# A change to a kernel

A Trainium2 kernel in raw Bass. Each change is traced through the code before it is run; then its result is given, and at the end why.

## The inputs

From the reference program:

~~~python
kernel_name = 'mk_adaln_d1_jaxref_r4_6a21e9'
~~~

The reference program's inputs, by name, type and shape:

~~~text
L0_attn_x: float32 [8, 512, 256]
L0_attn_wq: float32 [256, 256]
L0_attn_bq: float32 [256]
L0_attn_wk: float32 [256, 256]
L0_attn_bk: float32 [256]
L0_attn_wv: float32 [256, 256]
L0_attn_bv: float32 [256]
L0_attn_wo: float32 [256, 256]
L0_attn_bo: float32 [256]
L0_ffn_shared_up: float32 [2, 128, 256]
L0_ffn_shared_down: float32 [2, 256, 128]
L0_ffn_routed_up: float32 [16, 128, 256]
L0_ffn_routed_down: float32 [16, 256, 128]
L0_ffn_router_w: float32 [16, 256]
L0_c: float32 [8, 256]
L0_wmod: float32 [256, 1536]
~~~

## The kernel

This version passes the check below. Parts that the changes do not touch are left out, as marked.

~~~python
import concourse.bass as bass
from concourse import mybir
from contextlib import ExitStack
F32 = mybir.dt.float32
F16 = mybir.dt.float16
U32 = mybir.dt.uint32
I32 = mybir.dt.int32
ALU = mybir.AluOpType
ACT = mybir.ActivationFunctionType
AX = mybir.AxisListType
B, S, D = 8, 512, 256
H, DH = 16, 16
E, NSH, NEX = 128, 2, 18
NR, TOPK = NEX - NSH, 4
P = 128
TT = S // P
DC = D // P
G, GH = 4, 4
U = GH * TT
NGELU = 3
VW = DH + 1
NW, WL = 8, 2 * DC * NEX * E // 8
NST = 3
VROW = 2 * -(-(H * VW + P // 4 - VW) // 2)
EPS = 1e-5
SCALE = DH ** -0.5
MINGATE = 0.25
SETS = [0, 5, 10, 14, 18]
SETLEN = 5
NG = B * G
V_KINDS = ("max", "maxT", "oT", "wo", "v", "logit", "gateT")
R_KINDS = ("exp", "onT", "h1T", "qk", "h2T", "up")
AUG = (16 * 14, 16 * 12)
F_KINDS = ("onT", "h1T", "qk", "h2T")
NV, NRB = 3, 3
PER = {"max": 64, "maxT": 4, "exp": 64, "oT": 4, "onT": 2, "wo": 2, "v": 2, "logit": 1, "gateT": 1,
       "h1T": 2, "qk": 4, "h2T": 2, "up": NEX, "pv": 16, "down": NEX * TT}
FIRST, LIGHT = -1, 6
BESIDE = {
    ("stats1", 0): (-5, 2.9), ("rows1", 0): (-5, 8.9), ("x_pre", 0): (-6, 8.9),
    ("h1T", 0): (-4, 1.2), ("h1T", 1): (-4, 1.3),
    ("qk", 0): (-4, 14.9), ("qk", 1): (-3, 3.2), ("qk", 2): (-3, 15.2), ("qk", 3): (-2, 3.2),
    ("v", 0): (-1, 5.9), ("v", 1): (-1, 9.9),
    ("oT", 0): (4, 3.2), ("oT", 1): (4, 5.2), ("oT", 2): (4, 5.9), ("oT", 3): (4, 7.2),
    ("onT", 0): (4, 9.2), ("onT", 1): (4, 9.9), ("wo", 0): (4, 13.9), ("wo", 1): (4, 16),
    ("stats2", 0): (4, 18), ("rows2", 0): (4, 20), ("h2T", 0): (5, 5.2), ("h2T", 1): (5, 7.2),
    ("logit", 0): (5, 11.2), ("top8", 0): (5, 13.2), ("idx8", 0): (5, 13.9), ("hit", 0): (5, 15.2), ("chosen", 0): (5, 16),
    ("e16", 0): (6, 0), ("esum", 0): (6, 1.2), ("einv", 0): (6, 1.9), ("gates", 0): (6, 3.2), ("gateT", 0): (6, 5.9),
    ("final", 0): (10, 16), ("xg", 0): (3, 7.9),
    ("qk_out", 0): (-4, 16), ("qk_out", 1): (-3, 3.9), ("no_max", 0): (-3, 4.2), ("qk_in", 0): (-3, 5.2), ("qk_in", 1): (-3, 7.9),
    ("qk_out", 2): (-2, 0), ("qk_out", 3): (-2, 5.2), ("qk_in", 2): (-2, 6), ("qk_in", 3): (-2, 11.2),
    ("gates_out", 0): (6, 7.2), ("gates_in", 0): (6, 7.9), ("gates_in", 1): (6, 9.2), ("gates_in", 2): (7, 18), ("gates_in", 3): (8, 18),
    ("out", 0): (10, 17), ("gb", 0): (8, 2.9), ("ga", 0): (2, 13.9), ("x_post", 0): (2, 17)}
MOVED = {("qk", 2, 1): (1, 6), ("qk", 3, 1): (1, 11), ("qk_out", 2, 1): (1, 7), ("qk_out", 3, 1): (1, 12),
         ("qk_in", 2, 1): (1, 14), ("qk_in", 3, 1): (1, 15)}
HEAD = [("x_pre", 0, 1), ("h1T", 0, 0), ("h1T", 1, 0), ("qk", 0, 0), ("qk_out", 0, 0), ("qk", 1, 0), ("qk_out", 1, 0), ("no_max", 0, 0),
        ("qk", 2, 0), ("qk_in", 0, 0), ("qk_in", 1, 0), ("qk_out", 2, 0), ("qk", 3, 0), ("qk_out", 3, 0),
        ("qk_in", 2, 0), ("qk_in", 3, 0), ("v", 0, 0), ("v", 1, 0), ("wsplit", 0, 0), ("wsplit", 1, 0), ("wsplit", 2, 0),
        ("stats1", 0, 1), ("rows1", 0, 1),
        ("mods", 0, 0), ("stage", 3, 0), ("stage", 4, 0), ("stage", 5, 0)]
SPLITS = [(0, 3), (0, 7), (0, 11), (2, 11), (3, 9)]
LEAD = {"light": (12, 2, 8), "full": (0, 0, 2)}
EVEN = [1 + 2 * k for k in range(8)]
FULL = {"max": EVEN, "exp": [k + .5 for k in EVEN], "down": [.5 + 3.2 * k for k in range(5)], "up": [16.5 + k for k in range(5)],
        "gated": [17.6, 18.6, 19.6, 20.6, 24.1], "hi": [17.61, 18.61, 19.61, 20.61, 24.11], "turn": [18], "early": [24, 26, 27, 28],
        "pv": [24.5, 25.5, 26.5, 27.5], "ahead": [25.4, 26.4, 27.4, 28.4], "oraw": [28.9]}
LIGHTLY = {**FULL, "max": [1, 3, 5, 7, 9, 11, 13, 15], "turn": [3]}
AFTER = {**FULL, "down": [1 + 4.4 * k for k in range(5)], "up": [3 + 4.4 * k for k in range(5)],
         "gated": [7.4 + 4.4 * k for k in range(5)], "hi": [7.41 + 4.4 * k for k in range(5)]}
PLACES = [dict(FULL), dict(FULL), dict(FULL), dict(FULL), LIGHTLY, AFTER]
def act_slot(b, c):
    return (NEX * b + c) % SETLEN
def group(kind, g):
    return [(kind, g % G * U + u, g // G) for u in range(U)] if 0 <= g < NG else []
def pairs(items):
    return [items[k:k + 2] for k in range(0, len(items), 2)]
def lead(g):
    return LEAD["light" if g + 1 < LIGHT else "full"]
def slot(g, put):
    at = PLACES[4 if g < LIGHT else 5 if g >= NG else g % G]
    before = lead(g - 1) if g > FIRST else (0, 0, 0)
    done, _, begun = before
    maxima, exps = pairs(group("max", g + 1)[done:]), pairs(group("exp", g)[begun:])
    ahead, early = pairs(group("max", g + 2)[:lead(g)[0]]), pairs(group("exp", g + 1)[:lead(g)[2]])
    turn = [("maxT", (g + 1) % G, (g + 1) // G)] if 0 <= g + 1 < NG else []
    ups = [(c, b) for b in range(B) for k in range(4) if 4 * b + 6 + k == g for c in range(SETS[k], SETS[k + 1])]
    downs = [(c, b) for b in range(B) for k in range(4) if 4 * b + 7 + k == g for c in range(SETS[k], SETS[k + 1])]
    if g < LIGHT:
        cut = len(ahead) - lead(g)[1] // 2
        for k, items in enumerate(maxima + [turn] * len(turn) + ahead[:cut]):
            put(at["max"][8 * k // (len(maxima) + len(turn) + cut)] + .01 * k, *items)
        ahead = ahead[cut:]
    else:
        for k, items in enumerate(maxima):
            put(at["max"][8 - len(maxima) + k], *items)
        put(at["turn"][0], *turn)
    for k, items in enumerate(exps):
        put(at["exp"][8 * k // len(exps)] + .01 * k, *items)
    for k, (c, b) in enumerate(downs):
        for t in range(TT):
            put(at["down"][k] + .8 * t, ("down", TT * c + t, b))
    for k, (c, b) in enumerate(ups):
        put(at["up"][k], ("up", c, b))
        put(at["gated"][k], ("gated", c, b))
        put(at["hi"][k], ("act_hi", c, b))
    for k, items in enumerate(early):
        put(at["early"][k], *items)
    for k, items in enumerate(ahead):
        put(at["ahead"][k], *items)
    if 0 <= g < NG:
        for kc in range(TT):
            put(at["pv"][kc], ("pv", g % G * TT + kc, g // G))
        put(at["oraw"][0], ("oraw", g % G, g // G))
def plan():
    spots = []
    def put(g, place, *items):
        spots.extend((30 * g + place, len(spots) + k, item) for k, item in enumerate(items))
    for (kind, n), (at, usual) in BESIDE.items():
        for b in range(B):
            g, place = MOVED.get((kind, n, b), (at + 4 * b, usual))
# ... lines 121 to 128 left out
PLAN = plan()
def ring(kinds, banks):
    found, order, held, user = {}, list(range(banks)), [], {}
    for item in PLAN:
        values = kinds is V_KINDS and item[0] == "pv" and item[1] % TT == 0
        if item[0] in kinds or values:
# ... lines 135 to 145 left out
RINGS = {**ring(V_KINDS, NV), **ring(R_KINDS, NRB)}
F_RING = ring(F_KINDS, 2)
def wait(eng, sem, per, b, k):
    value = b * per + k
    if isinstance(value, int) and value <= 0:
        return
    eng.wait_ge(sem, value)
def block_kernel(nc, x, c_t, wmod, wqkvo, bqk_in, bv, bo, w_up, w_down, router, out):
    q_d = nc.dram_tensor("q_parts", (2, DC, P, S), F16, kind="Internal").ap()
    k_d = nc.dram_tensor("k_parts", (2, DC, P, S), F16, kind="Internal").ap()
    gmod_d = nc.dram_tensor("gate_mods", (B, 2 * D), F32, kind="Internal").ap()
    gate_d = nc.dram_tensor("gates_by_expert", (NR, S), F32, kind="Internal").ap()
    ctx = ExitStack()
    with ctx:
        def sb(name, shape, dt=F32):
            return ctx.enter_context(nc.sbuf_tensor(name, shape, dt))
        def sem(name):
            return ctx.enter_context(nc.semaphore(name))
# ... lines 164 to 175 left out
        ga_all, gb_all = sb("ga_all", [P, 1, D]), sb("gb_all", [P, 1, D])
        x_pre = sb("x_pre", [P, TT, D])
        x_post2 = [sb(f"x_post{b}", [P, TT, D]) for b in range(2)]
        rows = sb("rows", [P, TT, D])
# ... lines 180 to 184 left out
        q_aug = [sb(f"q_aug{n}", [P, H // 2, S], F16) for n in range(2)]
# ... lines 186 to 189 left out
        o_raw = sb("o_raw", [P, G, S])
# ... lines 191 to 215 left out
        VB = [ctx.enter_context(nc.psum_tensor(f"vector_bank{n}", [P, S], F32)) for n in range(NV)]
        RB = [ctx.enter_context(nc.psum_tensor(f"scalar_bank{n}", [P, S], F32)) for n in range(NRB)]
        DB = [ctx.enter_context(nc.psum_tensor(f"down_bank{n}", [P, S], F32)) for n in range(2)]
        def heads_of(row):
            return row[:, 0:H * VW].rearrange("p (h w) -> p h w", h=H)[:, :, 1:VW]
        def qk_part(part, n, b):
            return act[part][:, n, :] if b == 0 and n >= 2 else qk[part][:, n % 2, :]
        def piece(parts, n):
            part = parts[n // (NW // 2)]
            flat = part[:].rearrange("p a n -> p (a n)")
            n = n % (NW // 2)
            return flat[:, WL * n:WL * (n + 1)]
        made = {k: sem(f"made_{k}") for k in PER}
        taken = {k: sem(f"taken_{k}") for k in PER}
# ... lines 230 to 238 left out
        s_ga, s_gb = sem("ga_loaded"), sem("gb_loaded")
# ... lines 240 to 250 left out
        s_fin, s_sum, s_out = sem("experts_times_gb"), sem("experts_added"), sem("out_stored")
        s_aug0, s_aug1 = sem("first_score_operand_constants"), sem("other_operand_constants")
        block = ctx.enter_context(nc.Block())
        def bank(item):
            return (RB if item[0] in R_KINDS else VB)[RINGS[item][0]]
        def wait_bank(eng, item):
            if RINGS[item][1]:
                kind, n, b = RINGS[item][1]
                if kind == "pv":
                    wait(eng, taken["pv"], G, b, n // TT + 1)
                else:
                    wait(eng, taken[kind], PER[kind], b, n + 1)
        def wait_f(eng, item):
            if F_RING[item][1]:
                kind, n, b = F_RING[item][1]
                wait(eng, made_lo[kind], PER[kind], b, n + 1)
        @block.sync
        def _(sp):
            def stage(n):
                if n >= NST:
                    sp.wait_ge(s_wlo, n - NST + 1)
                src = w_up[P * (n // 2):P * (n // 2 + 1), WL * (n % 2):WL * (n % 2 + 1)] if n < NW // 2 else \
                    w_down[:, WL * (n - NW // 2):WL * (n - NW // 2 + 1)]
                sp.dma_start(w_st[:, n % NST, :], src).then_inc(s_wst[n % NST], 16)
# ... lines 275 to 288 left out
            for kind, n, b in PLAN:
# ... lines 290 to 298 left out
                elif kind == "qk_out":
                    wait(sp, s_aug[n // 2], AUG[n // 2], b, 0)
                    wait(sp, s_qklo, 4, b, n + 1)
                    for part in range(2):
                        sp.dma_start((q_d, k_d)[n % 2][part, n // 2], qk_part(part, n, b)).then_inc(s_qkst[n % 2], 16)
                elif kind == "qk_in":
                    m, t = divmod(n, 2)
# ... lines 306 to 308 left out
                    wait(sp, s_qkst[t], 64, b, 32 * (m + 1))
                    wait(sp, made["exp"], 64, b - 1, 0)
                    wait(sp, made["max"], 64, b - 1, 0)
                    for odd in range(2):
                        for row, part in ((0, 0), (16, t == 0), (48, t)):
                            src = (q_d, k_d)[t][int(part), m].rearrange("(p two d) t -> two d p t", two=2, d=DH)[odd]
                            at = 64 * odd + row
                            sp.dma_start((qa, ka)[t][at:at + DH, 4 * m:4 * m + 4, :], src).then_inc(s_aug[m], 16)
                elif kind == "no_max":
                    if b < 2:
                        sp.wait_ge(s_aug0, 2)
                        sp.wait_ge(s_aug1, 2 + 2 * TT)
                    wait(sp, made["exp"], 64, b - 1, 0)
                    for odd in range(2):
                        at = 64 * odd + 32
                        sp.dma_start(qa[at:at + 1, :, :], qa[at + 1:at + 2, :, :]).then_inc(s_aug[0], 16)
                elif kind == "gates_out":
                    wait(sp, taken["gateT"], 1, b, 1)
                    for m in range(2):
                        wait(sp, s_gld[m], 32, b, 0)
                    sp.dma_start(gate_d, gate_rows[:]).then_inc(s_gst, 16)
                elif kind == "gates_in":
                    if n == 0:
                        wait(sp, s_gst, 16, b, 16)
                    if b == 0 and n < 2:
                        sp.wait_ge(s_wlo, NW)
                    wait(sp, s_gated, NR, b, 4 * n - 4)
                    at = 4 * (n % 2)
                    sp.dma_start(gates[:, at:at + 4, :], gate_d[4 * n:4 * n + 4, :].partition_broadcast(P)
                                 ).then_inc(s_gld[n % 2], 16)
                elif kind == "out":
                    wait(sp, s_sum, 2, b, 2)
                    sp.dma_start(out[b].rearrange("(t p) d -> p t d", t=TT), x_post2[b % 2][:]).then_inc(s_out, 16)
                elif kind == "gb":
                    wait(sp, s_fin, 2, b, 0)
                    sp.dma_start(gb_all[:, 0, :], gmod_d[b, D:2 * D].partition_broadcast(P)).then_inc(s_gb, 16)
                elif kind == "ga":
                    sp.wait_ge(s_gm_st, 16)
                    wait(sp, taken["wo"], 2, b, 0)
                    sp.dma_start(ga_all[:, 0, :], gmod_d[b, 0:D].partition_broadcast(P)).then_inc(s_ga, 16)
                elif kind == "x_post":
                    wait(sp, s_out, 16, b - 1, 0)
                    sp.dma_start(x_post2[b % 2][:], x[b].rearrange("(t p) d -> p t d", t=TT)).then_inc(s_xpost, 16)
            sp.wait_ge(s_out, 16 * B)
            sp.wait_ge(s_gst, 16 * B)
            for m in range(2):
                sp.wait_ge(s_qkst[m], 64 * B)
        @block.gpsimd
        def _(pool):
            pool.memset(minus_half[:], -0.5).then_inc(s_const, 1)
            pool.memset(ident[:], 0.0).then_inc(s_const, 1)
            pool.memset(ident16[:], 0.0).then_inc(s_const, 1)
            pool.iota(expert_no[:], [[1, NR]], base=0, channel_multiplier=0).then_inc(s_const, 1)
            pool.wait_ge(s_const, 4)
            for m in (ident, ident16):
                pool.affine_select(out=m[:], in_=m[:], compare_op=ALU.not_equal, fill=1.0, base=0,
                                   pattern=[[-1, P]], channel_multiplier=1).then_inc(s_const, 1)
            pool.memset(neg_max[:], 0.0).then_inc(s_const, 1)
            pool.memset(q_aug[0][:].bitcast(U32), 0).then_inc(s_aug0, 1)
            pool.memset(k_aug[0][:].bitcast(U32), 0x3C003C00).then_inc(s_aug0, 1)
            def power(b, m, r, s_stats, s_rs):
                wait(pool, s_stats, 12, b, 8)
                pool.tensor_scalar(r[:], m[:, :, 1], EPS, None, ALU.add).then_inc(s_rs, 1)
                wait(pool, s_rs, 2, b, 1)
                pool.tensor_tensor(r[:], r[:], minus_half[:], ALU.pow).then_inc(s_rs, 1)
            power(0, mv[0], rstd[0], s_ln1, s_rs1)
            def lo_part(kind, n, b, hi, lo, s_lo):
                wait(pool, taken[kind], PER[kind], b, n + 1)
                pool.tensor_tensor(lo, f_ring[:, F_RING[kind, n, b][0], :], hi, ALU.subtract).then_inc(s_lo, 1)
            for kind, n, b in PLAN:
# ... lines 379 to 383 left out
                elif kind == "xg":
                    wait(pool, s_ga, 16, b, 16)
                    wait(pool, s_top, 15, b - 1, 11)
                    pool.tensor_tensor(ga_bo, ga_all[:, 0, :], bo_all[:], ALU.mult).then_inc(s_xg, 1)
                    wait(pool, s_xg, 2, b, 1)
                    wait(pool, s_xpost, 16, b, 16)
                    pool.tensor_tensor(x_post[:], x_post[:], ga_bo.unsqueeze(1).broadcast_to([P, TT, D]), ALU.add).then_inc(s_xg, 1)
                elif kind == "stats1" and b > 0:
                    power(b, mv[0], rstd[0], s_ln1, s_rs1)
                elif kind == "stats2":
                    power(b, mv[1], rstd[1], s_ln2, s_rs2)
                elif kind == "h1T":
                    lo_part(kind, n, b, h1[0][:, n, :], h1[1][:, n, :], s_h1lo)
                elif kind == "qk":
                    lo_part(kind, n, b, qk_part(0, n, b), qk_part(1, n, b), s_qklo)
                elif kind == "h2T":
                    lo_part(kind, n, b, z[0][:, n, :], z[1][:, n, :], s_h2lo)
                elif kind == "onT":
                    lo_part(kind, n, b, z[0][:, n, :], z[1][:, n, :], s_onlo)
                elif kind == "wo":
                    wait(pool, taken["wo"], 2, b, n + 1)
                    wait(pool, s_xg, 2, b, 2)
                    xs = x_post[:, 2 * n:2 * n + 2, :]
                    pool.tensor_tensor(xs, xs, rows[:, 2 * n:2 * n + 2, :], ALU.add).then_inc(s_x2, 1)
                elif kind == "final":
                    for m in range(2):
                        wait(pool, s_fin, 2, b, m + 1)
                        xs = x_post[:, 2 * m:2 * m + 2, :]
                        pool.tensor_tensor(xs, xs, rows[:, 2 * m:2 * m + 2, :], ALU.add).then_inc(s_sum, 1)
                elif kind == "act_hi":
                    wait(pool, s_ehi, NEX, b, n + 1)
                    if n < NSH:
                        wait(pool, taken["up"], NEX, b, n + 1)
                    c = act_slot(b, n)
                    pool.tensor_tensor(act[1][:, c, :], gelu[:, n % NGELU, :], act[0][:, c, :],
                                       ALU.subtract).then_inc(s_elo, 1)
        @block.scalar
        def _(scalar):
            scalar.wait_ge(s_ct, 16)
            scalar.activation(silu_t, ct_st, ACT.Exp, scale=-1.0).then_inc(s_silu, 1)
            for m in range(2):
                scalar.wait_ge(s_w4[m], 16)
                scalar.activation(w4[0][:, 2 * m:2 * m + 2].rearrange("p w c n -> p (w c n)"),
                                  w4_st[:, 4 * m:4 * m + 4, :].rearrange("p a n -> p (a n)"), ACT.Copy).then_inc(s_w4hi, 1)
            def split_out(item, src, hi, func, **how):
                f = f_ring[:, F_RING[item][0], :]
                scalar.activation(hi, src, func, **how)
                wait_f(scalar, item)
                scalar.activation(f, src, func, **how).then_inc(taken[item[0]], 1)
            for item in PLAN:
                kind, n, b = item
                z = z2[b % 2]
                if kind == "e16":
                    wait(scalar, s_top, 15, b, 9)
                    scalar.activation(e16[:], shifted[:], ACT.Exp).then_inc(s_e16, 1)
                elif kind == "wsplit":
                    scalar.wait_ge(s_wst[n % NST], 16 * (n // NST + 1))
                    scalar.activation(piece((wu[0], wd[0]), n), w_st[:, n % NST, :], ACT.Copy).then_inc(s_whi, 1)
                elif kind == "act_hi" and n >= NSH:
                    wait(scalar, made["down"], NEX * TT, b, (n + 1 - SETLEN) * TT)
                    wait(scalar, s_gated, NR, b, n - NSH + 1)
                    scalar.activation(act[0][:, act_slot(b, n), :], gelu[:, n % NGELU, :], ACT.Copy).then_inc(s_ehi, 1)
                if kind not in R_KINDS:
                    continue
                src = bank(item)
                wait(scalar, made[kind], PER[kind], b, n + 1)
                if kind == "exp":
                    g, kc = n // U, (n % U // 2) % TT
                    if n % 2 == 0:
                        wait(scalar, made["pv"], G * TT, b, (g - 1) * TT + kc + 1)
                    scalar.activation(probs[:, n % U, :], src[:], ACT.Exp, scale=SCALE).then_inc(taken[kind], 1)
                elif kind == "h1T":
                    if n == 0:
                        if b == 0:
                            scalar.wait_ge(s_mod0, 2)
                        wait(scalar, made["v"], 2, b, 0)
                    split_out(item, src[:], h1[0][:, n, :], ACT.Identity, bias=mods[:, b, n:n + 1], scale=mods[:, b, 2 + n:3 + n])
                elif kind == "qk":
                    if b == 0 and n == 0:
                        scalar.wait_ge(s_small, 64)
                    if b > 0:
                        wait(scalar, s_qkst[n % 2], 64, b, 32 * (n // 2))
                    split_out(item, src[:], qk_part(0, n, b), ACT.Identity, bias=bqk[:, n % 2 * 2 + n // 2:n % 2 * 2 + n // 2 + 1])
                elif kind == "onT":
                    wait(scalar, made["up"], NEX, b - 1, 0)
                    wait(scalar, made["logit"], 1, b - 1, 0)
                    split_out(item, src[:], z[0][:, n, :], ACT.Copy)
                elif kind == "h2T":
                    if n == 0:
                        if b == 0:
                            scalar.wait_ge(s_setup_v, 2)
                        wait(scalar, made["wo"], 2, b, 2)
                    split_out(item, src[:], z[0][:, n, :], ACT.Identity, bias=mods[:, b, 4 + n:5 + n], scale=mods[:, b, 6 + n:7 + n])
                elif kind == "up":
                    wait(scalar, s_elo, NEX, b, n - NGELU + 1)
                    if n < NSH:
                        wait(scalar, made["down"], NEX * TT, b, (n + 1 - SETLEN) * TT)
                        scalar.activation(act[0][:, act_slot(b, n), :], src[:], ACT.Gelu).then_inc(s_ehi, 1)
                    scalar.activation(gelu[:, n % NGELU, :], src[:], ACT.Gelu).then_inc(taken[kind], 1)
        @block.vector
        def _(dve):
            def ln_stats(src, st, m, s_ln, b, ready, per, k):
                wait(dve, ready, per, b, k)
                for t in range(TT):
                    dve.bn_stats(st[:, t, 0:6], src[:, t, :]).then_inc(s_ln, 1)
                for t in range(TT):
                    wait(dve, s_ln, 12, b, t + 1)
                    dve.bn_aggr(m[:, t, :], st[:, t, 0:6]).then_inc(s_ln, 1)
            def ln_rows(dst, src, m, r, s_ln, s_rs, b):
                wait(dve, s_rs, 2, b, 2)
                for t in range(TT):
                    dve.tensor_scalar(dst[:, t, :], src[:, t, :], m[:, t, 0:1], r[:, t:t + 1],
                                      ALU.subtract, ALU.mult).then_inc(s_ln, 1)
            dve.wait_ge(s_silu, 1)
            dve.tensor_scalar(silu_t, silu_t, 1.0, None, ALU.add).then_inc(s_silu, 1)
            dve.wait_ge(s_silu, 2)
            dve.reciprocal(silu_t, silu_t).then_inc(s_silu, 1)
            dve.wait_ge(s_silu, 3)
            dve.tensor_tensor(silu, silu_t, ct_st, ALU.mult).then_inc(s_silu, 1)
            ln_stats(x_pre, stats, mv[0], s_ln1, 0, s_xpre, 16, 16)
            ln_rows(rows1, x_pre, mv[0], rstd[0], s_ln1, s_rs1, 0)
            src = DB[0][:, 0:8 * B].rearrange("p (k b) -> p b k", k=8)
            dve.wait_ge(s_setup_mm, 1)
            for n, add in ((0, 0.0), (2, 1.0)):
                dve.tensor_scalar(mods[:, :, n:n + 2], src[:, :, n:n + 2], add, None, ALU.add).then_inc(s_mod0, 1)
            for m in range(2):
                lo4, hi4 = (w4[k][:, 2 * m:2 * m + 2].rearrange("p w c n -> p (w c n)") for k in (1, 0))
                dve.wait_ge(s_w4hi, m + 1)
                dve.tensor_tensor(lo4, w4_st[:, 4 * m:4 * m + 4, :].rearrange("p a n -> p (a n)"), hi4,
                                  ALU.subtract).then_inc(s_w4s, 1)
            dve.memset(q_aug[1][:].bitcast(U32), 0).then_inc(s_aug1, 1)
            dve.memset(k_aug[1][:].bitcast(U32), 0x3C003C00).then_inc(s_aug1, 1)
            for n in range(2):
# ... lines 517 to 519 left out
            for n, add in ((4, 0.0), (6, 1.0)):
                dve.tensor_scalar(mods[:, :, n:n + 2], src[:, :, n:n + 2], add, None, ALU.add).then_inc(s_setup_v, 1)
            g = DB[1][0:B, 0:2 * D]
            dve.wait_ge(s_setup_mm, 3)
            dve.tensor_scalar(gm[0], g, 0.0, 2.0, ALU.is_ge, ALU.mult).then_inc(s_setup_v, 1)
            dve.tensor_scalar(gm[1], g, -1.0, MINGATE, ALU.mult, ALU.max).then_inc(s_setup_v, 1)
            dve.wait_ge(s_setup_v, 4)
            dve.tensor_tensor(gm[1], gm[1], g, ALU.max).then_inc(s_setup_v, 1)
            dve.wait_ge(s_setup_v, 5)
            dve.scalar_tensor_tensor(gm[2], gm[0], -1.0, gm[1], ALU.add, ALU.mult).then_inc(s_setup_v, 1)
            dve.wait_ge(s_small, 64)
            dve.tensor_copy(wr[0][:], wr_st).then_inc(s_setup_v, 1)
            dve.wait_ge(s_setup_v, 7)
            dve.tensor_tensor(wr[1][:], wr_st, wr[0][:], ALU.subtract).then_inc(s_setup_v, 1)
            for item in PLAN:
# ... lines 535 to 539 left out
                elif kind == "rows1" and b > 0:
                    wait(dve, made["h1T"], 2, b, 0)
                    ln_rows(rows1, x_pre, mv[0], rstd[0], s_ln1, s_rs1, b)
                elif kind == "stats2":
# ... lines 544 to 546 left out
                elif kind == "top8":
                    wait(dve, taken["logit"], 1, b, 1)
                    for t in range(TT):
                        dve.max(top8[:, t, :], logits[:, t, :]).then_inc(s_top, 1)
# ... lines 551 to 556 left out
                elif kind == "hit":
                    w_top(8)
                    dve.tensor_tensor(hit[:], idx8[:, :, 0:TOPK].unsqueeze(3).broadcast_to([P, TT, TOPK, NR]),
                                      expert_no[:].unsqueeze(1).unsqueeze(1).broadcast_to([P, TT, TOPK, NR]),
                                      ALU.is_equal).then_inc(s_top, 1)
                elif kind == "chosen":
                    w_top(10)
                    dve.tensor_reduce(chosen[:], hit[:].rearrange("p t k e -> p t e k"), AX.X, ALU.add).then_inc(s_top, 1)
                elif kind == "esum":
                    wait(dve, s_e16, 1, b, 1)
                    dve.tensor_reduce(esum, e16[:], AX.X, ALU.add).then_inc(s_top, 1)
                elif kind == "einv":
                    w_top(12)
                    dve.reciprocal(esum, esum).then_inc(s_top, 1)
                    w_top(11)
                    dve.tensor_tensor(chosen[:], chosen[:], e16[:], ALU.mult).then_inc(s_top, 1)
                elif kind == "gates":
                    w_top(14)
                    dve.tensor_tensor(chosen[:], chosen[:], esum.unsqueeze(2).broadcast_to([P, TT, NR]),
                                      ALU.mult).then_inc(s_top, 1)
                elif kind == "final":
                    wait(dve, s_gb, 16, b, 16)
                    wait(dve, made["h2T"], 2, min(b + 1, B - 1), 2)
                    wait(dve, made["down"], NEX * TT, b, NEX * TT)
                    for m in range(2):
                        dve.tensor_tensor(rows[:, 2 * m:2 * m + 2, :], DB[m][:].rearrange("p (t d) -> p t d", t=2),
                                          gb_all[:, 0:1, :].broadcast_to([P, 2, D]), ALU.mult).then_inc(s_fin, 1)
                elif kind == "gated" and n >= NSH:
                    g = gelu[:, n % NGELU, :]
                    quarter, rest = divmod(n - NSH, 4)
                    if rest == 0:
                        wait(dve, s_gld[quarter % 2], 32, b, 16 * (quarter // 2 + 1))
                    wait(dve, taken["up"], NEX, b, n + 1)
                    dve.tensor_tensor(g, g, gates[:, (n - NSH) % 8, :], ALU.mult).then_inc(s_gated, 1)
                elif kind == "oraw":
                    wait(dve, made["oT"], 4, b, 0)
                    wait(dve, made["pv"], G * TT, b, TT * (n + 1))
                    dve.tensor_copy(o_raw[:, n, :], bank(("pv", n * TT, b))[:]).then_inc(taken["pv"], 1)
                if kind not in V_KINDS:
                    continue
                src = bank(item)
                done = taken[kind]
                wait(dve, made[kind], PER[kind], b, n + 1)
                if kind == "max":
                    u = n % U
                    at = 32 * (u // 8 * 2 + u % 2)
                    dve.tensor_reduce(neg_max[:, (u // 2) % TT, at:at + 1],
                                      src[:], AX.X, ALU.max, negate=True).then_inc(done, 1)
                elif kind == "maxT":
                    for j in range(GH):
                        at = 32 + 64 * (j % 2)
                        ins = dve.tensor_copy(q_aug[b % 2][at:at + 1, 2 * n + j // 2, :], src[:].bitcast(F16)[32 * j:32 * j + 1, 0:S])
                    ins.then_inc(done, 1)
                elif kind == "oT":
                    o = src[:].rearrange("p (h w) -> p h w", h=H)
                    if n == 0:
                        wait(dve, made["h2T"], 2, b, 0)
                        wait(dve, s_sum, 2, b - 1, 0)
                    dve.reciprocal(rsum[:, n % 2, :], o[:, :, 0]).then_inc(s_on, 1)
                    wait(dve, s_on, 4, b, n + 1)
                    dve.tensor_tensor(rows[:, n, :].rearrange("p (h w) -> p h w", h=H), o[:, :, 1:VW],
                                      rsum[:, n % 2, :].unsqueeze(2).broadcast_to([P, H, DH]), ALU.mult).then_inc(done, 1)
                elif kind == "wo":
                    if n == 0:
                        wait(dve, s_ga, 16, b, 16)
                    dve.tensor_tensor(rows[:, 2 * n:2 * n + 2, :], src[:].rearrange("p (t d) -> p t d", t=2),
                                      ga_all[:, 0:1, :].broadcast_to([P, 2, D]), ALU.mult).then_inc(done, 1)
                elif kind == "v":
                    if n == 0:
                        dve.wait_ge(s_aug1, 2 + 2 * TT)
                        wait(dve, made["pv"], G * TT, b - 1, 0)
                    by_head = bv_all[:].rearrange("p (h w) -> p h w", h=H)
                    for t in range(2):
                        ins = dve.tensor_tensor(heads_of(v_aug[b % 2][:, 2 * n + t, :]),
                                                src[:, t * D:(t + 1) * D].rearrange("p (h w) -> p h w", h=H),
                                                by_head, ALU.add)
                    ins.then_inc(done, 1)
                elif kind == "logit":
                    dve.tensor_copy(logits[:].rearrange("p t e -> p (t e)"), src[:, 0:TT * NR]).then_inc(done, 1)
# ... lines 636 to 639 left out
        def _(pe):
            def split_product(dst, pairs):
                terms = [(a, b) for st, mo in pairs for a, b in ((st[0], mo[0]), (st[0], mo[1]), (st[1], mo[0]))]
                for n, (a, b) in enumerate(terms):
                    ins = pe.matmul(dst, a, b, start=n == 0, stop=n == len(terms) - 1)
                return ins
            def modulations(part):
                pe.wait_ge(s_mod_in[min(part, 1)], 16)
                if part < 2:
                    for k, col in list(enumerate((0, D, 3 * D, 4 * D)))[2 * part:2 * part + 2]:
# ... lines 650 to 654 left out
                else:
                    for k, col in enumerate((2 * D, 5 * D)):
                        for c in range(DC):
                            ins = pe.matmul(DB[1][0:B, D * k:D * k + D], silu[:, c, :], wmod_st[:, c, col:col + D],
                                            start=c == 0, stop=c == DC - 1)
                ins.then_inc(s_setup_mm, 1)
            pe.wait_ge(s_silu, 4)
            modulations(0)
            pe.wait_ge(s_const, 7)
            def unit(n):
                u = n % U
                return (n // U) * 2 + u // 8, 64 * (u % 2), (u // 2) % TT
            for item in PLAN:
# ... lines 668 to 678 left out
                if kind in ("max", "exp"):
# ... lines 680 to 682 left out
                    if kind == "exp" and n % U == 0:
                        wait(pe, taken["maxT"], 4, b, n // U + 1)
                    st, mo = (qa, ka) if kind == "max" else (ka, qa)
                    pe.matmul(dst[:], st[at:at + 64, pair, t * P:(t + 1) * P], mo[at:at + 64, pair, :],
                              start=True, stop=True).then_inc(sig, 1)
                elif kind == "maxT":
                    wait(pe, taken["max"], PER["max"], b, U * (n + 1))
                    d16 = dst[:].bitcast(F16)
                    for t in range(TT):
                        ins = pe.transpose(d16[:, t * P:(t + 1) * P], neg_max[:, t, :], ident16[:])
                    ins.then_inc(sig, 1)
                elif kind == "pv":
                    g, kc = divmod(n, TT)
                    if n == 0:
                        wait(pe, taken["v"], 2, b, 2)
                    if kc == 0:
                        wait(pe, taken["exp"], 64, b, U * (g + 1))
                    for j in range(GH):
                        h = g * GH + j
                        u = (j // 2) * 8 + kc * 2 + j % 2
                        o = bank(("pv", g * TT, b))[32 * j:32 * j + 32, :]
                        ins = pe.matmul(o, v_aug[b % 2][:, kc, h * VW:h * VW + 32], probs[:, u, :], start=kc == 0, stop=kc == TT - 1)
                    ins.then_inc(sig, 1)
                elif kind == "h1T" or kind == "h2T" or kind == "onT":
                    if n == 0:
# ... lines 708 to 711 left out
                        else:
                            wait(pe, taken["oT"], 4, b, 4)
                    a = rows1 if kind == "h1T" else rows
                    for t in range(TT):
                        ins = pe.transpose(dst[:, t * P:(t + 1) * P], a[:, t, n * P:(n + 1) * P], ident[:])
                    ins.then_inc(sig, 1)
                elif kind == "oT":
                    if n == 0:
                        wait(pe, taken["pv"], 4, b, 4)
                    for g in range(G):
                        ins = pe.transpose(dst[:, g * P:(g + 1) * P], o_raw[:, g, n * P:(n + 1) * P], ident[:])
                    ins.then_inc(sig, 1)
                elif kind == "qk":
                    if n == 0:
# ... lines 726 to 734 left out
                elif kind == "v" or kind == "wo":
# ... lines 736 to 740 left out
                    for t in range(2):
                        tok = (2 * n + t) * P
                        ins = split_product(dst[:, t * D:(t + 1) * D],
                                            [([p[:, c, tok:tok + P] for p in a],
                                              [p[:, 2 if kind == "v" else 3, c, :] for p in w4]) for c in range(DC)])
                    ins.then_inc(sig, 1)
                elif kind == "logit":
                    wait(pe, s_h2lo, 2, b, 2)
                    for t in range(TT):
                        ins = split_product(dst[:, t * NR:(t + 1) * NR],
                                            [([p[:, c, t * P:(t + 1) * P] for p in z],
                                              [p[:, c, :] for p in wr]) for c in range(DC)])
                    ins.then_inc(sig, 1)
                elif kind == "gateT":
                    wait(pe, s_top, 15, b, 15)
                    for t in range(TT):
                        ins = pe.transpose(dst[0:NR, t * P:(t + 1) * P], chosen[:, t, :], ident[:])
                    ins.then_inc(sig, 1)
                elif kind == "up":
                    if b == 0 and n == 0:
                        pe.wait_ge(s_wlo, NW)
                    split_product(dst[:], [([p[:, c, n * E:(n + 1) * E] for p in wu],
                                            [p[:, c, :] for p in z]) for c in range(DC)]).then_inc(sig, 1)
                elif kind == "down":
                    c, t = divmod(n, TT)
                    if n == 0:
                        wait(pe, s_fin, 2, b, 0)
                    if t == 0:
                        wait(pe, s_elo, NEX, b, c + 1)
                    o = DB[t // 2][:, (t % 2) * D:(t % 2 + 1) * D]
                    for k, (a, w) in enumerate(((0, 0), (0, 1), (1, 0))):
                        ins = pe.matmul(o, act[a][:, act_slot(b, c), t * P:(t + 1) * P], wd[w][:, c, :],
                                        start=c == 0 and k == 0 and t % 2 == 0,
                                        stop=c == NEX - 1 and k == 2, skip_group_check=True)
                    ins.then_inc(sig, 1)
def kernel(**inputs):
    import numpy as np
    import concourse.bacc as bacc
    from concourse import mybir as mb
    from concourse.bass_utils import run_bass_kernel_spmd as run
    a = {k[3:]: np.asarray(v) for k, v in inputs.items()}
    laid = {
        "x": a["attn_x"], "c_t": a["c"].T, "wmod": a["wmod"],
# ... lines 784 to 791 left out
    for name, v in laid.items():
        v = np.ascontiguousarray(v)
        arrays[f"in_{name}"] = v
        args.append(nc.dram_tensor(f"in_{name}", v.shape, mb.dt.from_np(v.dtype), kind="ExternalInput").ap())
    out = nc.dram_tensor("out_0", (B, S, D), mb.dt.float32, kind="ExternalOutput").ap()
# ... lines 797 to 800 left out
~~~

## The check

Each version is built for the chip and then run in the instruction-level simulator with its race detector on. The run must end, and the outputs must be finite and agree with the reference within bounds. A version can fail by a data race, a semaphore race, a deadlock, NaN or inf, wrong values, a read of memory that it has not written, or a refusal by the build. The simulator fills memory that was never written with NaN and refuses most reads of bytes that still belong to an earlier tile.

## Change 1, to the kernel above

~~~diff
--- before.py
+++ after.py
@@ -46,11 +46,11 @@
     ("stats2", 0): (4, 18), ("rows2", 0): (4, 20), ("h2T", 0): (5, 5.2), ("h2T", 1): (5, 7.2),
     ("logit", 0): (5, 11.2), ("top8", 0): (5, 13.2), ("idx8", 0): (5, 13.9), ("hit", 0): (5, 15.2), ("chosen", 0): (5, 16),
     ("e16", 0): (6, 0), ("esum", 0): (6, 1.2), ("einv", 0): (6, 1.9), ("gates", 0): (6, 3.2), ("gateT", 0): (6, 5.9),
-    ("final", 0): (10, 16), ("xg", 0): (3, 7.9),
+    ("final", 0): (10, 16), ("final", 1): (10, 16.1), ("xg", 0): (3, 7.9),
     ("qk_out", 0): (-4, 16), ("qk_out", 1): (-3, 3.9), ("no_max", 0): (-3, 4.2), ("qk_in", 0): (-3, 5.2), ("qk_in", 1): (-3, 7.9),
     ("qk_out", 2): (-2, 0), ("qk_out", 3): (-2, 5.2), ("qk_in", 2): (-2, 6), ("qk_in", 3): (-2, 11.2),
     ("gates_out", 0): (6, 7.2), ("gates_in", 0): (6, 7.9), ("gates_in", 1): (6, 9.2), ("gates_in", 2): (7, 18), ("gates_in", 3): (8, 18),
-    ("out", 0): (10, 17), ("gb", 0): (8, 2.9), ("ga", 0): (2, 13.9), ("x_post", 0): (2, 17)}
+    ("out", 0): (10, 17), ("out", 1): (10, 17.1), ("gb", 0): (8, 2.9), ("ga", 0): (2, 13.9), ("x_post", 0): (2, 17)}
 MOVED = {("qk", 2, 1): (1, 6), ("qk", 3, 1): (1, 11), ("qk_out", 2, 1): (1, 7), ("qk_out", 3, 1): (1, 12),
          ("qk_in", 2, 1): (1, 14), ("qk_in", 3, 1): (1, 15)}
 HEAD = [("x_pre", 0, 1), ("h1T", 0, 0), ("h1T", 1, 0), ("qk", 0, 0), ("qk_out", 0, 0), ("qk", 1, 0), ("qk_out", 1, 0), ("no_max", 0, 0),
@@ -67,7 +67,13 @@
 LIGHTLY = {**FULL, "max": [1, 3, 5, 7, 9, 11, 13, 15], "turn": [3]}
 AFTER = {**FULL, "down": [1 + 4.4 * k for k in range(5)], "up": [3 + 4.4 * k for k in range(5)],
          "gated": [7.4 + 4.4 * k for k in range(5)], "hi": [7.41 + 4.4 * k for k in range(5)]}
+TURN_BY_SCALAR = (0, 1)
 PLACES = [dict(FULL), dict(FULL), dict(FULL), dict(FULL), LIGHTLY, AFTER]
+def by_scalar(item):
+    kind, n, b = item
+    return kind in ("maxT", "oraw") and b == 0 or kind == "maxT" and n in TURN_BY_SCALAR
+def downs_before_final(n, b):
+    return NEX * TT if n else NEX * TT - (2 if b < B - 1 else 2 * (NEX - SETS[3]))
 def act_slot(b, c):
     return (NEX * b + c) % SETLEN
 def group(kind, g):
@@ -98,7 +104,8 @@
         put(at["exp"][8 * k // len(exps)] + .01 * k, *items)
     for k, (c, b) in enumerate(downs):
         for t in range(TT):
-            put(at["down"][k] + .8 * t, ("down", TT * c + t, b))
+            apart = 50 * (t // 2) if b == B - 1 and c >= SETS[3] else 0
+            put(at["down"][k] + .8 * t + apart, ("down", TT * c + t, b))
     for k, (c, b) in enumerate(ups):
         put(at["up"][k], ("up", c, b))
         put(at["gated"][k], ("gated", c, b))
@@ -337,8 +344,9 @@
                     sp.dma_start(gates[:, at:at + 4, :], gate_d[4 * n:4 * n + 4, :].partition_broadcast(P)
                                  ).then_inc(s_gld[n % 2], 16)
                 elif kind == "out":
-                    wait(sp, s_sum, 2, b, 2)
-                    sp.dma_start(out[b].rearrange("(t p) d -> p t d", t=TT), x_post2[b % 2][:]).then_inc(s_out, 16)
+                    wait(sp, s_sum, 2, b, n + 1)
+                    sp.dma_start(out[b].rearrange("(t p) d -> p t d", t=TT)[:, 2 * n:2 * n + 2, :],
+                                 x_post2[b % 2][:, 2 * n:2 * n + 2, :]).then_inc(s_out, 16)
                 elif kind == "gb":
                     wait(sp, s_fin, 2, b, 0)
                     sp.dma_start(gb_all[:, 0, :], gmod_d[b, D:2 * D].partition_broadcast(P)).then_inc(s_gb, 16)
@@ -347,9 +355,9 @@
                     wait(sp, taken["wo"], 2, b, 0)
                     sp.dma_start(ga_all[:, 0, :], gmod_d[b, 0:D].partition_broadcast(P)).then_inc(s_ga, 16)
                 elif kind == "x_post":
-                    wait(sp, s_out, 16, b - 1, 0)
+                    wait(sp, s_out, 32, b - 1, 0)
                     sp.dma_start(x_post2[b % 2][:], x[b].rearrange("(t p) d -> p t d", t=TT)).then_inc(s_xpost, 16)
-            sp.wait_ge(s_out, 16 * B)
+            sp.wait_ge(s_out, 32 * B)
             sp.wait_ge(s_gst, 16 * B)
             for m in range(2):
                 sp.wait_ge(s_qkst[m], 64 * B)
@@ -405,11 +413,10 @@
                     wait(pool, s_xg, 2, b, 2)
                     xs = x_post[:, 2 * n:2 * n + 2, :]
                     pool.tensor_tensor(xs, xs, rows[:, 2 * n:2 * n + 2, :], ALU.add).then_inc(s_x2, 1)
-                elif kind == "final":
-                    for m in range(2):
-                        wait(pool, s_fin, 2, b, m + 1)
-                        xs = x_post[:, 2 * m:2 * m + 2, :]
-                        pool.tensor_tensor(xs, xs, rows[:, 2 * m:2 * m + 2, :], ALU.add).then_inc(s_sum, 1)
+                elif kind == "final" and b < B - 1:
+                    wait(pool, s_fin, 2, b, n + 1)
+                    xs = x_post[:, 2 * n:2 * n + 2, :]
+                    pool.tensor_tensor(xs, xs, rows[:, 2 * n:2 * n + 2, :], ALU.add).then_inc(s_sum, 1)
                 elif kind == "act_hi":
                     wait(pool, s_ehi, NEX, b, n + 1)
                     if n < NSH:
@@ -443,6 +450,17 @@
                     wait(scalar, made["down"], NEX * TT, b, (n + 1 - SETLEN) * TT)
                     wait(scalar, s_gated, NR, b, n - NSH + 1)
                     scalar.activation(act[0][:, act_slot(b, n), :], gelu[:, n % NGELU, :], ACT.Copy).then_inc(s_ehi, 1)
+                if kind == "oraw" and by_scalar(item):
+                    wait(scalar, made["oT"], 4, b, 0)
+                    wait(scalar, made["pv"], G * TT, b, TT * (n + 1))
+                    scalar.activation(o_raw[:, n, :], bank(("pv", n * TT, b))[:], ACT.Copy).then_inc(taken["pv"], 1)
+                elif kind == "maxT" and by_scalar(item):
+                    wait(scalar, made["maxT"], 4, b, n + 1)
+                    for j in range(GH):
+                        at = 32 + 64 * (j % 2)
+                        ins = scalar.activation(q_aug[b % 2][at:at + 1, 2 * n + j // 2, :],
+                                                bank(item)[:].bitcast(F16)[32 * j:32 * j + 1, 0:S], ACT.Copy)
+                    ins.then_inc(taken["maxT"], 1)
                 if kind not in R_KINDS:
                     continue
                 src = bank(item)
@@ -575,12 +593,17 @@
                     dve.tensor_tensor(chosen[:], chosen[:], esum.unsqueeze(2).broadcast_to([P, TT, NR]),
                                       ALU.mult).then_inc(s_top, 1)
                 elif kind == "final":
-                    wait(dve, s_gb, 16, b, 16)
-                    wait(dve, made["h2T"], 2, min(b + 1, B - 1), 2)
-                    wait(dve, made["down"], NEX * TT, b, NEX * TT)
-                    for m in range(2):
-                        dve.tensor_tensor(rows[:, 2 * m:2 * m + 2, :], DB[m][:].rearrange("p (t d) -> p t d", t=2),
-                                          gb_all[:, 0:1, :].broadcast_to([P, 2, D]), ALU.mult).then_inc(s_fin, 1)
+                    if n == 0:
+                        wait(dve, s_gb, 16, b, 16)
+                        wait(dve, made["h2T"], 2, min(b + 1, B - 1), 2)
+                    wait(dve, made["down"], NEX * TT, b, downs_before_final(n, b))
+                    part = rows[:, 2 * n:2 * n + 2, :]
+                    dve.tensor_tensor(part, DB[n][:].rearrange("p (t d) -> p t d", t=2),
+                                      gb_all[:, 0:1, :].broadcast_to([P, 2, D]), ALU.mult).then_inc(s_fin, 1)
+                    if b == B - 1:
+                        wait(dve, s_fin, 2, b, n + 1)
+                        xs = x_post[:, 2 * n:2 * n + 2, :]
+                        dve.tensor_tensor(xs, xs, part, ALU.add).then_inc(s_sum, 1)
                 elif kind == "gated" and n >= NSH:
                     g = gelu[:, n % NGELU, :]
                     quarter, rest = divmod(n - NSH, 4)
@@ -588,11 +611,11 @@
                         wait(dve, s_gld[quarter % 2], 32, b, 16 * (quarter // 2 + 1))
                     wait(dve, taken["up"], NEX, b, n + 1)
                     dve.tensor_tensor(g, g, gates[:, (n - NSH) % 8, :], ALU.mult).then_inc(s_gated, 1)
-                elif kind == "oraw":
+                elif kind == "oraw" and not by_scalar(item):
                     wait(dve, made["oT"], 4, b, 0)
                     wait(dve, made["pv"], G * TT, b, TT * (n + 1))
                     dve.tensor_copy(o_raw[:, n, :], bank(("pv", n * TT, b))[:]).then_inc(taken["pv"], 1)
-                if kind not in V_KINDS:
+                if kind not in V_KINDS or by_scalar(item):
                     continue
                 src = bank(item)
                 done = taken[kind]
@@ -763,9 +786,9 @@
                                             [p[:, c, :] for p in z]) for c in range(DC)]).then_inc(sig, 1)
                 elif kind == "down":
                     c, t = divmod(n, TT)
-                    if n == 0:
-                        wait(pe, s_fin, 2, b, 0)
-                    if t == 0:
+                    if c == 0 and t % 2 == 0:
+                        wait(pe, s_fin, 2, b - 1, t // 2 + 1)
+                    if t % 2 == 0:
                         wait(pe, s_elo, NEX, b, c + 1)
                     o = DB[t // 2][:, (t % 2) * D:(t % 2 + 1) * D]
                     for k, (a, w) in enumerate(((0, 0), (0, 1), (1, 0))):
~~~

### Trace

1. Hunks in order.
- `BESIDE`: adds `("final", 1)` at (10, 16.1) and `("out", 1)` at (10, 17.1). These are PLAN positions read by every engine.
- `TURN_BY_SCALAR`, `by_scalar`, `downs_before_final`: route `maxT`/`oraw` items and set a wait count on `made["down"]`.
- `slot`: the t = 2, 3 downs with c >= 14 of batch 7 move 50 places later.
- SP `out`: two half stores, `s_out` +16 each. `x_post` waits on `s_out` with 32 per batch; the tail waits for 32 * B.
- Pool `final`: one half per item, only for b < 7; `s_fin`, `s_sum`, `x_post`, `rows`.
- Scalar: `oraw` copies to `o_raw` and `maxT` copies to `q_aug`, incrementing `taken["pv"]` and `taken["maxT"]`.
- Vector `final`: one half per item; for b = 7 it also adds into `x_post` and increments `s_sum`. `oraw`/`maxT` are skipped when `by_scalar` holds.
- PE `down`: per-bank waits on `s_fin`; `s_elo` is waited at t = 0 and t = 2.

2. `maxT` on ScalarE, operands. The input is `bank(item)[:].bitcast(F16)[32*j:32*j+1, 0:S]`, an fp16 PSUM read at partitions 0, 32, 64, 96. The output is one SBUF row at partition 32 or 96. The Trainium skill's PSUM page lets ScalarE read any dtype at a multiple of its element size, and the write goes to SBUF, so the narrow PSUM write rule is not touched. The operands are legal.

3. Can `taken["maxT"]` be raised out of order by its two engines? For b >= 1, n = 0, 1 come from scalar and n = 2, 3 from vector. The first `exp` of group g waits on PE for `taken["maxT"]` at 4b + n//U + 1. The `early` list puts that exp at place 24 of slot g-1, while maxT(g+1) is transposed in slot g. PE therefore holds transpose g+1 until increment g has arrived. The increments are ordered, also from n = 3 of one batch to n = 0 of the next.

4. Does vector lose protection of `neg_max`? It formerly waited `made["maxT"]` before the next group's `max` writes; for scalar items it no longer does. Each vector `max` still waits `made["max"]` at 64b + n + 1. In `slot`, maxima of the following group come after the turn: light slots list `maxima + [turn] + ahead[:cut]`, and the remaining `ahead` items sit at 25.4. PE matmuls complete in program order by the skill's TensorE page, so the transposes have read `neg_max` before those `made["max"]` counts appear. The missing wait is covered.

5. `oraw` of batch 0 on scalar, with `taken["pv"]` 1..4 from scalar and 5 onward from vector. PE `oT` (n = 0, b = 0) waits `taken["pv"]` 4 at slot 4, place 3.2. The pv matmuls of batch 1 start at slot 4, place 24.5. Increment 5 follows increment 4. Vector's write to `o_raw` for b = 1 waits `made["oT"]` 4, so the earlier reads are done.

6. `final` counts. For b < 7, n = 0 waits 70 of the 72 downs; n = 68, 69 (c = 17, t = 0, 1) are the 69th and 70th, so `DB[0]` is complete. For b = 7 the count is 72 - 2*(18-14) = 64: 56 downs of c = 0..13 plus 8 with t = 0, 1. The delayed eight reach 72. Their places in slot 38 start at 1 + 1.6 + 50 = 52.6, beyond `final` 1 at 16.1, but PE has no wait on that `final`, so vector merely waits for PE to go on.

7. PE reuse of the down banks: `wait(pe, s_fin, 2, b - 1, t // 2 + 1)` gives 2(b-1)+1 for `DB[0]` and 2(b-1)+2 for `DB[1]`. At b = 0 the values are -1 and 0, which `wait` skips. At b = 1 they are 1 and 2, which match the two `s_fin` increments of batch 0. Each bank is free before its first new matmul.

8. `s_sum` has two incrementers: pool up to 14, vector for 15 and 16. Vector's `final` 0 of b = 7 waits 64 downs of that batch, which need `s_elo` from pool `act_hi` items in slots up to 37. Pool's `final` of b = 6 is at slot 34, places 16 and 16.1, earlier in pool order. A later Pool instruction finishing on all cores implies the earlier one did too, each core being FIFO. The order holds. The name `x_post` on vector is bound, if at all, in left-out lines 535 to 539; those lines decide it and nothing is inferred.

9. SP order around the split store. `put` records `(30 * g + place, len(spots) + k, item)`, and `BESIDE` items go to slot `at + 4 * b`. For batch 0, `out` 0 has key 30*10 + 17 = 317 and `out` 1 has 317.1. For batch 2, `x_post` has slot 2 + 8 = 10 and key 317. `out` precedes `x_post` in the dictionary, so `out` 0 wins the tie by its second field. Does `out` 1 also come before `x_post`? Its first field is 317.1, larger than 317, so it comes after. The sort itself is in left-out lines 121 to 128, but the key is printed; `MOVED` and `HEAD` touch none of these items.

10. Values for that order. `x_post` of b = 2 executes `wait(sp, s_out, 32, b - 1, 0)`, that is `s_out` >= 32. Stores issued earlier on SP: `out` (0, b = 0), worth 16. The other 16 comes from `out` (1, b = 0), which SP issues only after passing this wait. Only SP `out` branches raise `s_out`. The maximum reachable is 16, and SP stops there.

11. Was it safe before the change? The old wait was 16*(b-1) = 16, supplied by the single `out` of batch 0, at the same key 317 but inserted first. The tie-break served it; the new 17.1 falls outside the tie. For b = 0 and b = 1 the wait values are -32 and 0, so those trips pass, and b = 2 is the first blocked.

12. Does anything else free SP? Every later SP item is behind the wait, among them `gates_in`, `gb` and `qk_in` loads for later batches. Pool's `xg` for b = 2 waits `s_xpost` 48 and gets 32. The other engines run dry behind these.

13. Weighing. The scalar hand-over, the `final` counts and the bank waits close. The SP self-wait in steps 9 and 10 holds on every schedule, because it is program order on one queue. The unseen vector binding is only an unknown. The forecast is a hang at the `x_post` load of batch 2.

Verdict before the run: it deadlocks (chance of passing: 4 in 100).

### Result

The version deadlocked.

~~~text
DeadlockException: Deadlock detected!
simulate(): machine quiescent with 20 timeline(s) still parked — deadlock:
  core 0 I-2232: parked on SemWait { wait: SyncWait { sync_type: semaphore, id: 175, ant_name: Some("expert_lo_made"), wait_mode: sem_ge_imm, wait_value: Some(24), wait_reg: None }, receive_overhead_ns: 8 }
  core 0 I-325: parked on SemWait { wait: SyncWait { sync_type: semaphore, id: 178, ant_name: Some("out_stored"), wait_mode: sem_ge_imm, wait_value: Some(32), wait_reg: None }, receive_overhead_ns: 0 }
  core 0 I-4839: parked on SemWait { wait: SyncWait { sync_type: semaphore, id: 127, ant_name: Some("taken_up"), wait_mode: sem_ge_imm, wait_value: Some(27), wait_reg: None }, receive_overhead_ns: 7 }
  core 0 I-8460: parked on SemWait { wait: SyncWait { sync_type: semaphore, id: 127, ant_name: Some("taken_up"), wait_mode: sem_ge_imm, wait_value: Some(27), wait_reg: None }, receive_overhead_ns: 29 }
  core 0 I-913: parked on SemWait { wait: SyncWait { sync_type: semaphore, id: 150, ant_name: Some("x_post_loaded"), wait_mode: sem_ge_imm, wait_value: Some(48), wait_reg: None }, receive_overhead_ns: 35 }
[cut]
~~~

## Trying a fix

Steps 9 and 10 found it: the `out_stored` wait for 32 is the `x_post` wait of batch 2, keyed 317, ahead of `out` 1 at 317.1. `x_post_loaded` 48 is Pool's resulting wait. The message is cut. `x_post` must follow both half stores.

~~~diff
--- before.py
+++ after.py
@@ -51,5 +51,5 @@
     ("qk_out", 2): (-2, 0), ("qk_out", 3): (-2, 5.2), ("qk_in", 2): (-2, 6), ("qk_in", 3): (-2, 11.2),
     ("gates_out", 0): (6, 7.2), ("gates_in", 0): (6, 7.9), ("gates_in", 1): (6, 9.2), ("gates_in", 2): (7, 18), ("gates_in", 3): (8, 18),
-    ("out", 0): (10, 17), ("out", 1): (10, 17.1), ("gb", 0): (8, 2.9), ("ga", 0): (2, 13.9), ("x_post", 0): (2, 17)}
+    ("out", 0): (10, 17), ("out", 1): (10, 17.1), ("gb", 0): (8, 2.9), ("ga", 0): (2, 13.9), ("x_post", 0): (2, 17.2)}
 MOVED = {("qk", 2, 1): (1, 6), ("qk", 3, 1): (1, 11), ("qk_out", 2, 1): (1, 7), ("qk_out", 3, 1): (1, 12),
          ("qk_in", 2, 1): (1, 14), ("qk_in", 3, 1): (1, 15)}
~~~

Batch b's load gets key 30 * (2 + 4 * b) + 17.2, after both stores of batch b - 2 at 17 and 17.1, so 32 * (b - 1) is reachable for every b. `xg`, a slot later, still follows the load. No count or buffer changes. The remaining risk is a hidden fault in later batches: the split `final`, the shared `s_sum`, or the delayed downs of batch 7. Their counts close, so a pass is likely. Chance of passing: 87 in 100.

The patched version passed the check.

The run confirms that 17.2 puts the `x_post` load behind both half stores, and the pass shows no second fault in the simulator; the patched version was not run on a chip. The patch cures the fault: the wait for 32 per batch and the split store both stay. It gives up nothing of the change, and no second place with this slip shows in the printed code.

## Why change 1 failed

The rule comes from the code: SP issues its items in `PLAN` order, and a wait on that engine holds back every later store, so all the counts it needs from SP itself have to come from items placed before it.

Before the change one whole store raised the 16 that was awaited, and the tie in the key put that store first. A chip would hang too (not run).

The trace in hindsight. The trace's verdict was right, and steps 9 and 10 decided it; step 12 foresaw Pool's wait.

Step 9 rested on the left-out sort in `plan`; the deadlock and the passing repair bear out its order. Step 8 left open the binding of `x_post` on the vector engine, in left-out lines. The patched version keeps that code and passes, so the doubt is settled as far as the simulator goes. The hand-over of `maxT` and `oraw` to ScalarE, the split `final` counts and the bank waits in steps 2 to 7 also stand unchanged in the patched version.

To carry over. When a store is split and the wait on its semaphore is raised, check that every part which the wait needs, and which the waiting engine issues itself, stands before the wait in that engine's order. Compute the keys for the batches whose wait is positive, beginning with the first; a place that was safe only through a tie does not cover a second item placed slightly later.
